# A change to a kernel

A Trainium2 kernel in raw Bass. Each change is traced through the code before it is run; then its result is given, and at the end why.

## The inputs

From the reference program:

~~~python
kernel_name = 'mk_audio_tower_d1_tok_audfeat768_r4_4eade9'
~~~

The reference program's inputs, by name, type and shape:

~~~text
x: float32 [128, 125, 192]
L0_tok_gamma: float32 [192]
L0_tok_beta: float32 [192]
L0_tok_w: float32 [192]
L0_tok_b: float32 [1]
L0_attn_w_qkv: float32 [192, 2304]
L0_attn_w_out: float32 [768, 192]
L0_attn_b_out: float32 [192]
L0_ffn_shared_gate: float32 [192, 384]
L0_ffn_shared_up: float32 [192, 384]
L0_ffn_shared_down: float32 [384, 192]
L0_ffn_routed_gate: float32 [3, 192, 384]
L0_ffn_routed_up: float32 [3, 192, 384]
L0_ffn_routed_down: float32 [3, 384, 192]
L0_ffn_router_w: float32 [192, 3]
L0_ffn_routing_bias: float32 [3]
~~~

## The kernel

This version passes the check below. Parts that the changes do not touch are left out, as marked.

~~~python
from contextlib import ExitStack
import concourse.bass as bass
from concourse import mybir
ALU = mybir.AluOpType
ACT = mybir.ActivationFunctionType
F32 = mybir.dt.float32
F32R = mybir.dt.float32r
I16 = mybir.dt.int16
AX_X = mybir.AxisListType.X
LN_EPS = 1e-5
HEADS = 12
DH = 64
TOPK = 2
class Group:
# ... lines 15 to 21 left out
    def index(self):
        return self.count(1, 0)
def wait(eng, sem, g, per, k):
    v = g.count(per, k)
    if not isinstance(v, int) or v > 0:
        eng.wait_ge(sem, v)
def wait_apart(eng, sem, g, per, k, passed):
    wait(eng, sem, g, per, k)
    eng.sem_inc(passed, 1)
def audio_tower_kernel(nc, x, gamma, beta, tok_w, tok_b, w_qkv, w_out, b_out, sh_gate, sh_up, sh_down,
                       rt_gate, rt_up, rt_down, router_w, routing_bias, out):
    B, N, D = x.shape
    KEEP = int(N * 0.7)
    GB = 4
    NG = B // GB
    TOK = GB * KEEP
    NT = 3
    TT = TOK // NT
    D1 = 128
    D2 = D - D1
    INNER = HEADS * DH
    E = rt_gate.shape[0]
    NE = E + 1
    I = sh_gate.shape[1]
    IC = I // 128
    HC = NE * IC
    QK = 2 * INNER // 128
    OC = INNER // 128
    HU = 4
    UNITS = GB * HEADS // HU
    PH = HEADS // 2
    VH = INNER // 2
    VW = DH + 1
    NPR = QK + 2 * GB
    WC = 3 * INNER + NE * 2 * I
    PIECE = 768
    NPQ = 3 * INNER // PIECE
# ... lines 59 to 61 left out
    PAIRS = [(b, t) for b in range(GB) for t in range(NT)
             if b * KEEP < (t + 1) * TT and (b + 1) * KEEP > t * TT]
    NP = len(PAIRS)
    with ExitStack() as ctx:
        def sb(name, shape, dt=F32):
            return ctx.enter_context(nc.sbuf_tensor(name, shape, dt))
        def sem(name):
            return ctx.enter_context(nc.semaphore(name))
        w_hi = sb("w_hi", [128, 2, WC], F32R)
# ... lines 71 to 77 stand in the diff
        gw = sb("gw", [128, D])
        brow = sb("brow", [128, D])
        wrow = sb("wrow", [128, D])
        bias_o = sb("bias_o", [128, D])
# ... lines 82 to 93 stand in the diff
        h = sb("h", [TT, NT, D])
        hb = sb("hb", [TT, NT, D])
        h2 = sb("h2", [TT, NT, D])
        acc = sb("acc", [TT, NT, D])
        xn = sb("xn", [TT, NT, D])
        xs = sb("xs", [TT, NT, 3 * 128], F32R)
        lst = sb("lst", [TT, NT, 6])
        lmv = sb("lmv", [TT, NT, 2])
        lrs = sb("lrs", [TT, NT])
        xT = sb("xT", [128, 3, TOK], F32R)
        yT = sb("yT", [128, 3, TOK], F32R)
# ... lines 105 to 111 left out
        mx = sb("mx", [KEEP, 2, HU])
        rsum = sb("rsum", [KEEP, 2, HU])
        o = sb("o", [KEEP, GB * PH, 2 * DH])
        hT = sb("hT", [128, HC, TOK])
        th = sb("th", [128, 2, TOK])
# ... lines 117 to 122 stand in the diff
        keep = sb("keep", [TT, NT, E])
        den = sb("den", [TT, NT, 2])
        rden = sb("rden", [TT, NT])
        cw = sb("cw", [TT, NT, E])
# ... lines 127 to 134 stand in the diff
            xt_pe xev_a xev_d prj prj_a prj_d
# ... lines 136 to 145 stand in the diff
        block = ctx.enter_context(nc.Block())
        @block.sync
        def _(sp):
            def bcast(dst, src, done):
                sp.dma_start(dst[:, :], src.partition_broadcast(128)).then_inc(S[done], 16)
# ... lines 151 to 180 left out
            sp.dma_start(score0[:, 1:2], tok_b.partition_broadcast(128)).then_inc(S["ld_const"], 16)
            load_piece(0)
# ... lines 183 to 194 stand in the diff
                             rt_down[e].rearrange("(c p) d -> p c d", p=128)).then_inc(S["ld_small"], 16)
            sp.wait_ge(S["sel"], 2)
            load_x(Group(None, 1))
            for k in range(NPQ, NPW):
# ... lines 199 to 211 left out
            sp.wait_ge(S["st_out"], 16 * NG)
        @block.tensor
        def _(pe):
            mm = nc.tensor.matmul
            def rank_rows(g):
# ... lines 217 to 230 stand in the diff
                    dst = ps[0:TT, 2, t * D:(t + 1) * D] if t < NT - 1 else ps[0:TT, 3, 0:D]
                    for n in mine:
                        last = mm(dst, mask[:, n, :], xt[:, PAIRS[n][0], :], start=(n == mine[0]), stop=(n == mine[-1]))
                    if t >= NT - 2:
                        last.then_inc(S["sel"], 1)
            def to_features(banks, done):
                for k in range(3):
                    for t in range(NT):
                        last = mm(ps[:, banks[k], t * TT:(t + 1) * TT], xs[:, t, 128 * k:128 * (k + 1)].bitcast(F32),
                                  ident[0:TT, 0:TT], start=True, stop=True, is_transpose=True)
                    last.then_inc(done, 1)
            def tokens_to_features(g):
                wait(pe, S["x_hi"], g, 1, 1)
# ... lines 244 to 250 stand in the diff
                    bk = GU0 + n % 4
                    if n < 4:
# ... lines 253 to 259 stand in the diff
                            pe.wait_ge(S["w_his"], k + 1)
                            pe.wait_ge(S["w_los_d"], k + 1)
                    if n < QK:
                        dst = bank(bk, 128, TOK)
# ... lines 264 to 266 left out
                    for k, (hl, wc, xk) in enumerate(TERMS):
                        w = half[hl]
                        if n < QK:
                            last = mm(dst, w[:, wc, 128 * n:128 * (n + 1)], xT[:, xk, :], start=(k == 0), stop=(k == 4))
                        else:
                            c0 = 2 * INNER + VH * f
# ... lines 273 to 284 stand in the diff
                r = DH * (u % 2)
                for i, (b, c) in enumerate(pairs_of(u)):
                    last = mm(ps[0:KEEP, u % 2, i * KEEP:(i + 1) * KEEP], qk[r:r + DH, c, KEEP * b:KEEP * (b + 1)],
                              qk[r:r + DH, QK // 2 + c, KEEP * b:KEEP * (b + 1)], start=True, stop=True)
# ... lines 289 to 297 stand in the diff
                              start=True, stop=True, is_transpose=True)
# ... lines 299 to 304 stand in the diff
                    wait(pe, S["onm"], g, UNITS, u)
                for i, (b, c) in enumerate(pairs_of(u)):
                    last = mm(ps[0:KEEP, 3, i * VW:(i + 1) * VW], pT[:, u % 2, i, :], v1[:, b, 2 * c + u % 2, :],
                              start=True, stop=True)
                last.then_inc(S["pv_pe"], 1)
            def gate_up(g, c, projected):
                if c == 0:
                    wait(pe, S["yev_a"], g, 2, 2)
                    wait(pe, S["yev_d"], g, 1, 1)
                    if g.reg is None and g.off == 0:
# ... lines 315 to 322 stand in the diff
                    wait(pe, S["hts"], g, HC, c - 1)
                e, ic = divmod(c, IC)
                for up in range(2):
                    dst = bank(GU0 + 2 * (c % 2) + up, 128, TOK)
                    c0 = 3 * INNER + e * 2 * I + up * I + 128 * ic
                    for k, (hl, wc, xk) in enumerate(TERMS):
                        last = mm(dst, half[hl][:, wc, c0:c0 + 128], yT[:, xk, :], start=(k == 0), stop=(k == 4))
                    last.then_inc(S["up_pe" if up else "gate_pe"], 1)
            def down(g, n):
                t, pair = divmod(n, 2)
# ... lines 333 to 339 stand in the diff
                    for c in range(IC):
                        ex = 2 * pair + e
                        last = mm(ps[0:TT, GU0 + n % 4, D * e:D * (e + 1)], hT[:, ex * IC + c, TT * t:TT * (t + 1)],
                                  w_down[:, ex, c, :], start=(c == 0), stop=(c == IC - 1))
                last.then_inc(S["dn_pe"], 1)
            def out_to_features(g, c):
# ... lines 346 to 350 left out
                for b in range(GB):
                    last = mm(ps[:, c % 2, KEEP * b:KEEP * (b + 1)], o[:, b * PH + c, :],
                              ident[0:KEEP, 0:KEEP], start=True, stop=True, is_transpose=True)
                last.then_inc(S["ot_pe"], 1)
            def project_out(g, nxt):
                wait(pe, S["oev_a"], g, OC // 2, OC // 2)
                wait(pe, S["oev_d"], g, OC // 2, OC // 2)
# ... lines 358 to 364 stand in the diff
                        last = mm(dst, oT[:, c, TT * t:TT * (t + 1)], w_o[:, c, :], start=(c == 0), stop=(c == OC - 1))
                    if t >= NT - 2:
                        last.then_inc(S["wo_pe"], 1)
# ... lines 368 to 399 stand in the diff
                    if ffn and c + 1 < 2 * NT:
                        down(g + -1, c + 1)
                if nxt:
                    tokens_to_features(g + 1)
# ... lines 404 to 419 stand in the diff
            step(Group(None, NG - 2), True, True, False)
            step(Group(None, NG - 1), True, False, False)
            step(Group(None, NG), True, False, False, attn=False)
        @block.scalar
        def _(act):
            af = nc.scalar.activation
            def split_weights(k):
                loads = sum(3 if m < NPQ else 6 for m in range(k % 2, k + 1, 2))
                act.wait_ge(S[f"ld_w{k % 2}"], 16 * loads)
                af(w_hi[:, :, PIECE * k:PIECE * (k + 1)], stage[:, k % 2, :, :], ACT.Copy).then_inc(S["w_his"], 1)
# ... lines 430 to 435 left out
            def high_part_tokens(g):
                wait(act, S["x_norm"], g, 1, 1)
                wait(act, S["yt_pe"], g + -1, 3, 0)
                af(xs[:, :, 0:D], xn[:, :, :], ACT.Copy).then_inc(S["x_hi"], 1)
            def high_part_experts(g, nxt):
                wait(act, S["y_norm"], g, 1, 1)
# ... lines 442 to 447 stand in the diff
            def projected(g, n):
                wait(act, S["prj"], g, NPR, n + 1)
                if n < QK:
                    af(qk[:, n, :], bank(GU0 + n % 4, 128, TOK), ACT.Copy).then_inc(S["prj_a"], 1)
                else:
                    b, f = divmod(n - QK, 2)
                    af(v1[:, b, f * 6:f * 6 + 6, 0:DH],
                       bank(GU0 + n % 4, KEEP, VH).rearrange("q (a d) -> q a d", d=DH), ACT.Copy).then_inc(S["prj_a"], 1)
# ... lines 456 to 465 left out
            def tanh_gate(g, c):
                wait(act, S["gate_pe"], g, HC, c + 1)
                if c >= 2:
                    wait(act, S["hts"], g, HC, c - 1)
                af(th[:, c % 2, :], bank(GU0 + 2 * (c % 2), 128, TOK), ACT.Tanh, scale=0.5).then_inc(S["tanhs"], 1)
            def out_features(g, c):
                wait(act, S["ot_pe"], g, OC, c + 1)
                af(oT[:, c, :], bank(c % 2, 128, TOK), ACT.Copy).then_inc(S["oev_a"], 1)
            def router_exp(g):
                wait(act, S["rz"], g, 1, 1)
# ... lines 476 to 485 stand in the diff
                    copy_selected(g + 1)
                if attn:
                    out_features(g, 0)
                    out_features(g, 2)
                if nxt:
# ... lines 491 to 518 stand in the diff
            step(first, False, True, True)
            with act.Fori(1, NG - 2) as i:
# ... lines 521 to 525 left out
        def _(dve):
            v = nc.vector
            def split_low(k):
                dve.wait_ge(S["w_his"], k + 1)
                v.tensor_tensor(w_lo[:, :, PIECE * k:PIECE * (k + 1)], stage[:, k % 2, :, :],
                                w_hi[:, :, PIECE * k:PIECE * (k + 1)].bitcast(F32), ALU.subtract).then_inc(S["w_los_d"], 1)
            def score_stats(g):
                wait(dve, S["ld_x"], g, 16, 16)
# ... lines 534 to 553 stand in the diff
                wait(dve, S["f_rank"], g, 2 * GB, 2 * b)
                v.scalar_tensor_tensor(out=junk[:, 1, :], in0=row, scalar=s, in1=earlier[:, :], op0=ALU.is_equal,
                                       op1=ALU.mult, accum_out=rk[:, 1, b:b + 1]).then_inc(S["f_rank"], 1)
            def masks(g):
                wait(dve, S["f_rank"], g, 2 * GB, 2 * GB)
                v.tensor_tensor(rk[:, 2, :], rk[:, 0, :], rk[:, 1, :], ALU.add).then_inc(S["f_rk"], 1)
                wait(dve, S["f_rk"], g, 3, 1)
                v.tensor_scalar(rk[:, 3, :], rk[:, 2, :], float(KEEP), 4096.0, ALU.is_ge, ALU.mult).then_inc(S["f_rk"], 1)
                wait(dve, S["f_rk"], g, 3, 2)
                v.tensor_tensor(rk[:, 3, :], rk[:, 3, :], rk[:, 2, :], ALU.add).then_inc(S["f_rk"], 1)
                wait(dve, S["f_rk"], g, 3, 3)
                wait(dve, S["sel"], g, 2, 0)
                for b in range(GB):
                    mine = [n for n, (c, t) in enumerate(PAIRS) if c == b]
                    a, z_ = mine[0], mine[-1] + 1
                    v.tensor_scalar(mask[:, a:z_, :], place[:, a:z_, :], rk[:, 3, b:b + 1], None,
                                    ALU.is_equal).then_inc(S["f_mask"], 1)
# ... lines 571 to 576 left out
            def normalise(src, g, k, other, split):
# ... lines 578 to 580 left out
                for t in range(NT):
                    last = v.tensor_scalar(xn[:, t, :], src[:, t, :], lmv[:, t, 0:1], lrs[:, t:t + 1],
                                           ALU.subtract, ALU.mult)
                last.then_inc(S[k + "_norm"], 1)
            def features(dst, bk, src, g, done):
                wait(dve, src, g, 3, 2)
                v.tensor_copy(dst[:, 1, :], bank(bk, 128, TOK)).then_inc(done, 1)
            def projected(g, n):
                wait(dve, S["prj"], g, NPR, n + 1)
                if n < QK:
                    v.tensor_copy(qk[:, n, :], bank(GU0 + n % 4, 128, TOK)).then_inc(S["prj_d"], 1)
                else:
# ... lines 593 to 627 stand in the diff
                v.tensor_copy(oT[:, c, :], bank(c % 2, 128, TOK)).then_inc(S["oev_d"], 1)
            def combine(g, n):
                t, pair = divmod(n, 2)
                if n == 0:
                    wait(dve, S["cws"], g, 1, 1)
                    wait(dve, S["st_out"], g, 16, 0)
                wait(dve, S["dn_pe"], g, 2 * NT, n + 1)
                bk = ps[0:TT, GU0 + n % 4, :]
                a = acc[:, t, :]
                def mine(k):
                    wait(dve, S["comb"], g, CS, 4 * t + k)
                if pair == 0:
                    v.tensor_tensor(a, bk[:, 0:D], h2[:, t, :], ALU.add).then_inc(S["comb"], 1)
                    mine(1)
                    v.scalar_tensor_tensor(out=a, in0=bk[:, D:2 * D], scalar=cw[:, t, 0:1], in1=a, op0=ALU.mult,
                                           op1=ALU.add).then_inc(S["comb"], 1)
                else:
                    mine(2)
                    v.scalar_tensor_tensor(out=a, in0=bk[:, 0:D], scalar=cw[:, t, 1:2], in1=a, op0=ALU.mult,
                                           op1=ALU.add).then_inc(S["comb"], 1)
                    mine(3)
                    v.scalar_tensor_tensor(out=a, in0=bk[:, D:2 * D], scalar=cw[:, t, 2:3], in1=a, op0=ALU.mult,
                                           op1=ALU.add).then_inc(S["comb"], 1)
            def residual(g):
                wait(dve, S["hbs"], g, 1, 1)
                wait(dve, S["wo_pe"], g, 2, 1)
                v.tensor_tensor(h2[:, 0:2, :], ps[0:TT, 1, 0:2 * D].rearrange("q (t d) -> q t d", t=2), hb[:, 0:2, :],
                                ALU.add).then_inc(S["h2s"], 1)
# ... lines 656 to 665 stand in the diff
                wait(dve, S["rone"], g, 1, 1)
                v.reciprocal(pr[:, :, :], ez[:, :, :]).then_inc(S["rprob"], 1)
            def router_share(g):
                wait(dve, S["rkeep"], g, 4, 4)
# ... lines 670 to 677 stand in the diff
                        router_share(g + -1)
                    if not attn and s == 0:
# ... lines 680 to 690 stand in the diff
                if nxt:
                    wait(dve, S["hev"], g + 1, 2, 2)
# ... lines 693 to 699 left out
                if ffn:
                    combine(g + -1, 2)
                if attn:
# ... lines 703 to 714 stand in the diff
                    features(xT, 3, S["xt_pe"], g + 1, S["xev_d"])
                if nxt2:
                    score_dots(g + 2)
                if attn:
# ... lines 719 to 738 stand in the diff
                                   op1=ALU.add, accum_out=score0[:, 0:1]).then_inc(S["c_bw"], 1)
# ... lines 740 to 746 stand in the diff
            split_low(0)
            score_dots(first)
            split_low(1)
            dve.wait_ge(S["c_mask"], 2 + NP)
# ... lines 751 to 756 left out
            ln_stats(h, first, "x")
            normalise(h, first, "x", "y", first + -1)
# ... lines 759 to 770 stand in the diff
            step(Group(None, NG - 2), True, True, False)
            step(Group(None, NG - 1), True, False, False)
            step(Group(None, NG), True, False, False, attn=False)
        @block.gpsimd
        def _(pool):
            q = nc.gpsimd
# ... lines 777 to 782 stand in the diff
            pool.wait_ge(S["c_mask"], 1)
            q.affine_select(out=earlier[:, :], in_=earlier[:, :], compare_op=ALU.is_gt, fill=0.0, base=0,
                            pattern=[[-1, N]], channel_multiplier=1).then_inc(S["c_mask"], 1)
            for n, (b, t) in enumerate(PAIRS):
                q.iota(place[:, n, :], pattern=[[1, TT]], base=TT * t - KEEP * b,
# ... lines 788 to 807 stand in the diff
                wait(pool, S[k + "_hi"], g, 1, 1)
                q.tensor_tensor(xs[:, :, D:D + D2], xn[:, :, D1:D], xs[:, :, D1:D].bitcast(F32), ALU.subtract)
                q.tensor_tensor(xs[:, :, 2 * 128:3 * 128], xn[:, :, 0:D1], xs[:, :, 0:D1].bitcast(F32),
                                ALU.subtract).then_inc(S[k + "_lo"], 1)
# ... lines 812 to 822 left out
                q.tensor_tensor(cmp[:, :, 2], p1, p2, ALU.subtract).then_inc(S["rcmp"], 1)
                wait_apart(pool, S["rcmp"], g, 4, 1, S["passed_p"])
                q.tensor_scalar(cmp[:, :, 0:3], cmp[:, :, 0:3], 0.0, None, ALU.is_ge).then_inc(S["rcmp"], 1)
                wait_apart(pool, S["rcmp"], g, 4, 2, S["passed_p"])
                q.tensor_scalar(cmp[:, :, 3:6], cmp[:, :, 0:3], -1.0, 1.0, ALU.mult, ALU.add).then_inc(S["rcmp"], 1)
# ... lines 828 to 830 left out
                q.tensor_tensor(keep[:, :, 2], cmp[:, :, 1], cmp[:, :, 2], ALU.mult).then_inc(S["rcmp"], 1)
                wait_apart(pool, S["rcmp"], g, 4, 4, S["passed_p"])
                q.tensor_scalar(keep[:, :, :], keep[:, :, :], -1.0, 1.0, ALU.mult, ALU.add).then_inc(S["rkeep"], 1)
                wait(pool, S["rkeep"], g, 4, 1)
                q.tensor_tensor(keep[:, :, :], keep[:, :, :], pr[:, :, :], ALU.mult).then_inc(S["rkeep"], 1)
                wait(pool, S["rkeep"], g, 4, 2)
                q.tensor_tensor(den[:, :, 0], keep[:, :, 0], keep[:, :, 1], ALU.add).then_inc(S["rkeep"], 1)
                wait(pool, S["rkeep"], g, 4, 3)
                q.tensor_tensor(den[:, :, 1], den[:, :, 0], keep[:, :, 2], ALU.add).then_inc(S["rkeep"], 1)
# ... lines 840 to 842 left out
            def split_low(k):
                pool.wait_ge(S["w_his"], k + 1)
                q.tensor_tensor(w_lo[:, :, PIECE * k:PIECE * (k + 1)], stage[:, k % 2, :, :],
                                w_hi[:, :, PIECE * k:PIECE * (k + 1)].bitcast(F32), ALU.subtract).then_inc(S["w_los_p"], 1)
            def step(g, ffn, nxt, nxt2, attn=True):
                if ffn:
                    router_pick(g + -1)
                if nxt:
# ... lines 851 to 857 stand in the diff
                    residual_bias(g + 1)
# ... lines 859 to 869 stand in the diff
            step(first, False, True, True)
# ... lines 871 to 890 left out
    for i, (shape, dtype) in enumerate(_OUTS):
# ... lines 892 to 896 left out
~~~

## The check

Each version is built for the chip and then run in the instruction-level simulator with its race detector on. The run must end, and the outputs must be finite and agree with the reference within bounds. A version can fail by a data race, a semaphore race, a deadlock, NaN or inf, wrong values, a read of memory that it has not written, or a refusal by the build. The simulator fills memory that was never written with NaN and refuses most reads of bytes that still belong to an earlier tile.

## Change 1, to the kernel above

~~~diff
--- before.py
+++ after.py
@@ -71,7 +71,7 @@
         w_lo = sb("w_lo", [128, 2, WC], F32R)
         w_down = sb("w_down", [128, NE, IC, D])
         w_o = sb("w_o", [128, OC, D])
-        w_router = sb("w_router", [128, 2, E])
+        w_router = sb("w_router", [128, E, D])
         ident = sb("ident", [128, 128])
         earlier = sb("earlier", [N, N])
         place = sb("place", [N, NP, TT], I16)
@@ -82,12 +82,14 @@
         bias_r = sb("bias_r", [128, E])
         score0 = sb("score0", [128, 2])
         neg_half = sb("neg_half", [128, GB])
+        eps = sb("eps", [128, GB])
         xt = sb("xt", [N, GB, D])
         xc = sb("xc", [N, GB, D])
         bst = sb("bst", [N, GB, 6])
         mv = sb("mv", [N, GB, 2])
         rstd = sb("rstd", [N, GB])
-        score = sb("score", [N, 2, GB])
+        neg_mean = sb("neg_mean", [N, GB])
+        score = sb("score", [N, 3, GB])
         junk = sb("junk", [N, 2, N])
         rk = sb("rk", [N, 4, GB])
         mask = sb("mask", [N, NP, TT])
@@ -117,6 +119,7 @@
         stage = hT[:, :, :].rearrange("p c n -> p (c n)")[:, 0:4 * PIECE].rearrange(
             "p (r a n) -> p r a n", r=2, a=2)
         z = sb("z", [TT, NT, E])
+        rjunk = sb("rjunk", [TT, E, D])
         ez = sb("ez", [TT, NT, E])
         pr = sb("pr", [TT, NT, E])
         cmp = sb("cmp", [TT, NT, 6])
@@ -127,8 +130,8 @@
         ps = ctx.enter_context(nc.psum_tensor("ps", [128, 8, 512], F32))
         GU0 = 4
         names = """ld_const ld_bias ld_w0 ld_w1 ld_x st_out ld_small
-            c_ident c_mask c_ones c_neg c_gw c_bw c_s0 w_his w_los_d w_los_p
-            f_bn f_aggr f_eps f_rstd f_xc f_dot f_score f_bc f_rank f_rk f_mask
+            c_ident c_mask c_ones c_neg c_gw c_bw c_s0 c_rw w_his w_los_d w_los_p
+            f_bn f_aggr f_negmu f_eps f_rstd f_xc f_dot f_scale f_score f_bc f_rank f_rk f_mask
             sel hev hbs
             x_bn x_aggr x_eps x_rstd x_norm x_hi x_lo
             y_bn y_aggr y_eps y_rstd y_norm y_hi y_lo
@@ -136,10 +139,16 @@
             s_pe smax ssub sexp t_pe pte pv_pe orec onm ot_pe oev_a oev_d wo_pe h2s
             yt_pe yev_a yev_d gate_pe up_pe tanhs silus hts dn_pe comb
             passed_d passed_p
-            rt_pe rz rexp rone rprob rcmp rkeep rden_s cws""".split()
+            rdot rz rexp rone rprob rcmp rkeep rden_s cws""".split()
         S = {n: sem("s_" + n) for n in names}
         def bank(k, parts, cols):
             return ps[0:parts, k, 0:cols]
+        DVE_OUT = [n for n in range(NPR) if n % 4 == 3]
+        ACT_OUT = [n for n in range(NPR) if n % 4 != 3]
+        def copied(eng, g, n):
+            d, a = sum(m <= n for m in DVE_OUT), sum(m <= n for m in ACT_OUT)
+            wait(eng, S["prj_a"], g, len(ACT_OUT), a)
+            wait(eng, S["prj_d"], g, len(DVE_OUT), d)
         TERMS = [("lo", 0, 0), ("hi", 0, 2), ("lo", 1, 1), ("hi", 1, 1), ("hi", 0, 0)]
         half = {"hi": w_hi, "lo": w_lo}
         CS = 4 * NT
@@ -183,12 +192,11 @@
             load_piece(1)
             bcast(bias_o, b_out, "ld_bias")
             bcast(bias_r, routing_bias, "ld_bias")
+            sp.dma_start(rjunk[:, :, :].rearrange("q e d -> q (e d)"),
+                         router_w.rearrange("d e -> (d e)").partition_broadcast(TT)).then_inc(S["ld_bias"], 16)
             for k in range(2, NPQ):
                 load_piece(k)
             sp.dma_start(w_o[:, :, :], w_out.rearrange("(c p) d -> p c d", p=128)).then_inc(S["ld_small"], 16)
-            sp.dma_start(w_router[:, 0, :], router_w[0:D1, :]).then_inc(S["ld_small"], 16)
-            sp.dma_start(w_router[0:D2, 1, :], router_w[D1:D, :]).then_inc(S["ld_small"], 16)
-            sp.dma_start(w_router[D2:2 * D2, 1, :], router_w[D1:D, :]).then_inc(S["ld_small"], 16)
             sp.dma_start(w_down[:, 0, :, :], sh_down.rearrange("(c p) d -> p c d", p=128)).then_inc(S["ld_small"], 16)
             for e in range(E):
                 sp.dma_start(w_down[:, e + 1, :, :],
@@ -217,14 +225,15 @@
                 wait(pe, S["f_score"], g, 1, 1)
                 wait(pe, S["xev_d"], g + -1, 1, 1)
                 for b in range(GB):
-                    last = mm(ps[0:N, 3, b * N:(b + 1) * N], score[:, 1, b:b + 1].to_broadcast([N, N]),
+                    last = mm(ps[0:N, 3, b * N:(b + 1) * N], score[:, 2, b:b + 1].to_broadcast([N, N]),
                               ident[0:N, 0:N], start=True, stop=True, is_transpose=True)
                 last.then_inc(S["f_bc"], 1)
-            def select(g):
-                wait(pe, S["f_mask"], g, GB, GB)
-                wait(pe, S["ld_x"], g, 16, 16)
-                wait(pe, S["pte"], g, UNITS, 0)
-                for t in range(NT):
+            def select(g, tiles):
+                if 0 in tiles:
+                    wait(pe, S["f_mask"], g, GB, GB)
+                    wait(pe, S["ld_x"], g, 16, 16)
+                    wait(pe, S["pte"], g, UNITS, 0)
+                for t in tiles:
                     if t == NT - 1:
                         wait(pe, S["onm"], g, UNITS, 0)
                     mine = [n for n, (b, u) in enumerate(PAIRS) if u == t]
@@ -244,7 +253,7 @@
                 wait(pe, S["x_lo"], g, 1, 1)
                 wait(pe, S["oev_a"], g, OC // 2, 0)
                 to_features((2, 3, 0), S["xt_pe"])
-            def project(g, rows):
+            def project(g, rows, experts):
                 wait(pe, S["xev_a"], g, 2, 2)
                 wait(pe, S["xev_d"], g, 1, 1)
                 for n in range(NPR):
@@ -253,7 +262,10 @@
                         wait(pe, S["comb"], g + -2, CS, CS)
                     else:
                         m = n - 4
-                        wait(pe, S["prj_a" if m % 2 == 0 else "prj_d"], g, NPR // 2, m // 2 + 1)
+                        if m in DVE_OUT:
+                            wait(pe, S["prj_d"], g, len(DVE_OUT), DVE_OUT.index(m) + 1)
+                        else:
+                            wait(pe, S["prj_a"], g, len(ACT_OUT), ACT_OUT.index(m) + 1)
                     if g.reg is None and g.off == 0:
                         k = min(n * 128 // PIECE, NPQ - 1)
                         if n in (0, PIECE // 128, QK):
@@ -273,12 +285,14 @@
                             last = mm(dst, xT[:, xk, KEEP * b:KEEP * (b + 1)], w[:, wc, c0:c0 + VH],
                                       start=(k == 0), stop=(k == 4))
                     last.then_inc(S["prj"], 1)
-                    if n == 5 and rows is not None:
+                    if n == 6 and rows is not None:
                         rank_rows(rows)
+                    if n == 15 and experts is not None:
+                        experts_to_features(experts)
             def scores(g, u):
                 if u == 0:
-                    wait(pe, S["prj_a"], g, NPR // 2, NPR // 2)
-                    wait(pe, S["prj_d"], g, NPR // 2, NPR // 2)
+                    copied(pe, g, QK - 1)
+                    wait(pe, S["yev_d"], g + -1, 1, 1)
                     wait(pe, S["yev_a"], g + -1, 2, 2)
                 if u >= 2:
                     wait(pe, S["ssub"], g, UNITS, u - 1)
@@ -289,9 +303,7 @@
                 last.then_inc(S["s_pe"], 1)
             def transpose_p(g, u):
                 wait(pe, S["sexp"], g, UNITS, u + 1)
-                if u == 0:
-                    wait(pe, S["rz"], g + -1, 1, 1)
-                else:
+                if u > 0:
                     wait(pe, S["pte"], g, UNITS, u)
                 for k in range(HU):
                     last = mm(ps[0:KEEP, 2, k * KEEP:(k + 1) * KEEP], p[:, u % 2, k, :], ident[0:KEEP, 0:KEEP],
@@ -299,6 +311,8 @@
                 last.then_inc(S["t_pe"], 1)
             def weigh_v(g, u, ranked=False):
                 wait(pe, S["pte"], g, UNITS, u + 1)
+                if u == 0:
+                    copied(pe, g, NPR - 1)
                 if u == 0 and ranked:
                     wait(pe, S["f_rank"], g + 1, 2 * GB, 2 * GB)
                 if u > 0:
@@ -315,8 +329,7 @@
                         pe.wait_ge(S["w_his"], NPW)
                         pe.wait_ge(S["w_los_p"], NPW - NPQ)
                 if c == 0 and projected:
-                    wait(pe, S["prj_a"], g + 1, NPR // 2, NPR // 2)
-                    wait(pe, S["prj_d"], g + 1, NPR // 2, NPR // 2)
+                    copied(pe, g + 1, NPR - 1)
                 if c == 0 and not projected:
                     wait(pe, S["comb"], g, CS, 0)
                 if c >= 2:
@@ -333,7 +346,7 @@
                 if n == 0:
                     wait(pe, S["hts"], g, HC, HC)
                     if g.reg is None and g.off == 0:
-                        pe.wait_ge(S["ld_small"], 16 * (4 + NE))
+                        pe.wait_ge(S["ld_small"], 16 * (1 + NE))
                 if n >= 4:
                     wait(pe, S["comb"], g, CS, 2 * (n - 3))
                 for e in range(2):
@@ -358,7 +371,7 @@
                 if nxt:
                     wait(pe, S["xev_a"], g + 1, 2, 1)
                 if g.reg is None and g.off == 0:
-                    pe.wait_ge(S["ld_small"], 16 * (4 + NE))
+                    pe.wait_ge(S["ld_small"], 16 * (1 + NE))
                 for t in range(NT):
                     dst = ps[0:TT, 1, t * D:(t + 1) * D] if t < NT - 1 else ps[0:TT, 2, 0:D]
                     for c in range(OC):
@@ -368,32 +381,25 @@
             def experts_to_features(g):
                 wait(pe, S["y_hi"], g, 1, 1)
                 wait(pe, S["y_lo"], g, 1, 1)
-                to_features((0, 2, 1), S["yt_pe"])
-            def router(g):
-                wait(pe, S["yev_a"], g, 2, 2)
-                wait(pe, S["yev_d"], g, 1, 1)
-                for t in range(NT):
-                    for k, (yk, wk) in enumerate(((2, 0), (1, 1), (0, 0))):
-                        last = mm(ps[0:TT, 2, 4 * t:4 * t + E],
-                                  yT[:, yk, TT * t:TT * (t + 1)].bitcast(F32),
-                                  w_router[:, wk, :], start=(k == 0), stop=(k == 2))
-                last.then_inc(S["rt_pe"], 1)
+                to_features((2, 0, 1), S["yt_pe"])
             def step(g, ffn, nxt, nxt2, attn=True):
                 for s in range(UNITS + 1):
                     if attn and s < UNITS:
                         scores(g, s)
-                    if ffn and s < UNITS:
-                        gate_up(g + -1, s, attn)
+                    if ffn and s >= 1:
+                        gate_up(g + -1, s - 1, attn)
                     if attn and s >= 1:
                         transpose_p(g, s - 1)
                     if attn and s >= 2:
                         weigh_v(g, s - 2, nxt)
+                if nxt:
+                    select(g + 1, range(NT - 1))
+                if attn:
+                    weigh_v(g, UNITS - 1)
                 if ffn:
                     down(g + -1, 0)
-                if attn:
-                    weigh_v(g, UNITS - 1)
-                if nxt:
-                    select(g + 1)
+                if nxt:
+                    select(g + 1, [NT - 1])
                 for c in range(OC):
                     if attn:
                         out_to_features(g, c)
@@ -404,16 +410,15 @@
                 if attn:
                     project_out(g, nxt)
                 if nxt:
-                    project(g + 1, g + 2 if nxt2 else None)
-                if attn:
+                    project(g + 1, g + 2 if nxt2 else None, g)
+                elif attn:
                     experts_to_features(g)
-                    router(g)
             pe.wait_ge(S["c_ident"], 2)
             first = Group(None)
             rank_rows(first)
-            select(first)
+            select(first, range(NT))
             tokens_to_features(first)
-            project(first, first + 1)
+            project(first, first + 1, None)
             step(first, False, True, True)
             with pe.Fori(1, NG - 2) as i:
                 step(Group(i), True, True, True)
@@ -442,6 +447,11 @@
                 if nxt:
                     wait(act, S["xt_pe"], g + 1, 3, 3)
                 af(xs[:, :, 0:D], xn[:, :, :], ACT.Copy).then_inc(S["y_hi"], 1)
+            def centre(g):
+                wait(act, S["f_negmu"], g, 1, 1)
+                wait(act, S["f_dot"], g, GB, 0)
+                for b in range(GB):
+                    af(xc[:, b, :], xt[:, b, :], ACT.Identity, bias=neg_mean[:, b:b + 1]).then_inc(S["f_xc"], 1)
             def features(dst, k, bk, src, g, done):
                 wait(act, src, g, 3, k + 1)
                 af(dst[:, k, :], bank(bk, 128, TOK), ACT.Copy).then_inc(done, 1)
@@ -476,10 +486,10 @@
                 af(ez[:, :, :], z[:, :, :], ACT.Exp, scale=-1.0).then_inc(S["rexp"], 1)
             def step(g, ffn, nxt, nxt2, attn=True):
                 for s in range(UNITS + 1):
+                    if ffn and s >= 1:
+                        tanh_gate(g + -1, s - 1)
                     if attn and s < UNITS:
                         exponentials(g, s)
-                    if ffn and s < UNITS:
-                        tanh_gate(g + -1, s)
                     if attn and s >= 1:
                         copy_pT(g, s - 1)
                 if nxt:
@@ -491,28 +501,37 @@
                     high_part_tokens(g + 1)
                 if attn:
                     out_features(g, 4)
+                if nxt2:
+                    centre(g + 2)
                 if nxt:
                     features(xT, 0, 2, S["xt_pe"], g + 1, S["xev_a"])
                     features(xT, 2, 0, S["xt_pe"], g + 1, S["xev_a"])
-                    for n in range(0, 6, 2):
+                    for n in ACT_OUT[0:5]:
                         projected(g + 1, n)
                 if attn:
                     high_part_experts(g, nxt)
                 if nxt:
-                    for n in range(6, NPR, 2):
+                    for n in ACT_OUT[5:12]:
                         projected(g + 1, n)
                 if attn:
-                    features(yT, 0, 0, S["yt_pe"], g, S["yev_a"])
+                    features(yT, 0, 2, S["yt_pe"], g, S["yev_a"])
                     features(yT, 2, 1, S["yt_pe"], g, S["yev_a"])
+                if nxt:
+                    for n in ACT_OUT[12:]:
+                        projected(g + 1, n)
+                if attn:
                     router_exp(g)
             first = Group(None)
-            for k in range(NPQ):
+            split_weights(0)
+            centre(first)
+            for k in range(1, NPQ):
                 split_weights(k)
             copy_selected(first)
             high_part_tokens(first)
+            centre(first + 1)
             features(xT, 0, 2, S["xt_pe"], first, S["xev_a"])
             features(xT, 2, 0, S["xt_pe"], first, S["xev_a"])
-            for n in range(0, NPR, 2):
+            for n in ACT_OUT:
                 projected(first, n)
             for k in range(NPQ, NPW):
                 split_weights(k)
@@ -534,20 +553,26 @@
                 for b in range(GB):
                     v.bn_stats(bst[:, b, :], xt[:, b, :]).then_inc(S["f_bn"], 1)
                 wait(dve, S["f_bn"], g, GB, GB)
-                wait_apart(dve, S["f_xc"], g, GB, 0, S["passed_d"])
+                wait_apart(dve, S["f_eps"], g, 1, 0, S["passed_d"])
                 for b in range(GB):
                     v.bn_aggr(mv[:, b, :], bst[:, b, :]).then_inc(S["f_aggr"], 1)
+                wait(dve, S["f_aggr"], g, GB, GB)
+                wait(dve, S["f_xc"], g, GB, 0)
+                v.tensor_scalar(neg_mean[:, :], mv[:, :, 0], -1.0, None, ALU.mult).then_inc(S["f_negmu"], 1)
             def score_dots(g):
                 for b in range(GB):
                     wait(dve, S["f_xc"], g, GB, b + 1)
                     v.tensor_tensor_reduce(out=xc[:, b, :], in0=xc[:, b, :], in1=gw[0:N, :], scale=1.0, scalar=0.0,
                                            op0=ALU.mult, op1=ALU.add, accum_out=score[:, 0, b:b + 1]).then_inc(S["f_dot"], 1)
                 wait(dve, S["f_dot"], g, GB, GB)
-                v.tensor_scalar(score[:, 1, :], score[:, 0, :], score0[0:N, 0:1], None, ALU.add).then_inc(S["f_score"], 1)
+                wait(dve, S["f_rstd"], g, 1, 1)
+                v.tensor_tensor(score[:, 1, :], score[:, 0, :], rstd[:, :], ALU.mult).then_inc(S["f_scale"], 1)
+                wait(dve, S["f_scale"], g, 1, 1)
+                v.tensor_scalar(score[:, 2, :], score[:, 1, :], score0[0:N, 0:1], None, ALU.add).then_inc(S["f_score"], 1)
             def rank(g, b):
                 wait(dve, S["f_bc"], g, 1, 1)
                 row = ps[0:N, 3, b * N:(b + 1) * N]
-                s = score[:, 1, b:b + 1]
+                s = score[:, 2, b:b + 1]
                 wait(dve, S["f_rank"], g, 2 * GB, 2 * b - 1)
                 v.tensor_scalar(junk[:, 0, :], row, s, None, ALU.is_gt, ALU.add,
                                 accum_out=rk[:, 0, b:b + 1]).then_inc(S["f_rank"], 1)
@@ -593,35 +618,40 @@
                     b, f = divmod(n - QK, 2)
                     v.tensor_copy(v1[:, b, f * 6:f * 6 + 6, 0:DH],
                                   bank(GU0 + n % 4, KEEP, VH).rearrange("q (a d) -> q a d", d=DH)).then_inc(S["prj_d"], 1)
+            def row_max(g, u):
+                wait(dve, S["s_pe"], g, UNITS, u + 1)
+                v.tensor_reduce(mx[:, u % 2, :], bank(u % 2, KEEP, HU * KEEP).rearrange("q (a m) -> q a m", a=HU),
+                                AX_X, ALU.max).then_inc(S["smax"], 1)
             def shift_scores(g, u):
-                s = bank(u % 2, KEEP, HU * KEEP).rearrange("q (a m) -> q a m", a=HU)
-                m = mx[:, u % 2, :]
-                wait(dve, S["s_pe"], g, UNITS, u + 1)
-                v.tensor_reduce(m, s, AX_X, ALU.max).then_inc(S["smax"], 1)
                 wait(dve, S["smax"], g, UNITS, u + 1)
                 if u >= 2:
                     wait(dve, S["t_pe"], g, UNITS, u - 1)
-                v.tensor_tensor(p[:, u % 2, :, :], s, m.unsqueeze(2).to_broadcast([KEEP, HU, KEEP]),
+                v.tensor_tensor(p[:, u % 2, :, :], bank(u % 2, KEEP, HU * KEEP).rearrange("q (a m) -> q a m", a=HU),
+                                mx[:, u % 2, :].unsqueeze(2).to_broadcast([KEEP, HU, KEEP]),
                                 ALU.subtract).then_inc(S["ssub"], 1)
-            def normalise_out(g, u):
+            def row_sums(g, u):
                 wait(dve, S["pv_pe"], g, UNITS, u + 1)
                 s = bank(3, KEEP, HU * VW).rearrange("q (a d) -> q a d", a=HU)
-                r = rsum[:, u % 2, :]
-                v.reciprocal(r, s[:, :, DH]).then_inc(S["orec"], 1)
+                v.reciprocal(rsum[:, u % 2, :], s[:, :, DH]).then_inc(S["orec"], 1)
+            def normalise_out(g, u):
+                s = bank(3, KEEP, HU * VW).rearrange("q (a d) -> q a d", a=HU)
                 wait(dve, S["orec"], g, UNITS, u + 1)
                 if u == 0:
                     wait(dve, S["ot_pe"], g, OC, 0)
                 k = HU * (u // 2)
-                v.tensor_tensor(o[:, k:k + HU, DH * (u % 2):DH * (u % 2 + 1)], s[:, :, 0:DH], r.unsqueeze(2).to_broadcast([KEEP, HU, DH]),
+                v.tensor_tensor(o[:, k:k + HU, DH * (u % 2):DH * (u % 2 + 1)], s[:, :, 0:DH],
+                                rsum[:, u % 2, :].unsqueeze(2).to_broadcast([KEEP, HU, DH]),
                                 ALU.mult).then_inc(S["onm"], 1)
-            def hidden(g, c):
+            def gated(g, c):
                 wait(dve, S["tanhs"], g, HC, c + 1)
                 t = th[:, c % 2, :]
                 v.scalar_tensor_tensor(out=t, in0=t, scalar=1.0, in1=bank(GU0 + 2 * (c % 2), 128, TOK), op0=ALU.add,
                                        op1=ALU.mult).then_inc(S["silus"], 1)
+            def hidden(g, c):
                 wait(dve, S["silus"], g, HC, c + 1)
                 wait(dve, S["up_pe"], g, HC, c + 1)
-                v.scalar_tensor_tensor(out=hT[:, c, :], in0=t, scalar=0.5, in1=bank(GU0 + 2 * (c % 2) + 1, 128, TOK),
+                v.scalar_tensor_tensor(out=hT[:, c, :], in0=th[:, c % 2, :], scalar=0.5,
+                                       in1=bank(GU0 + 2 * (c % 2) + 1, 128, TOK),
                                        op0=ALU.mult, op1=ALU.mult).then_inc(S["hts"], 1)
             def out_features(g, c):
                 wait(dve, S["ot_pe"], g, OC, c + 1)
@@ -656,10 +686,17 @@
                 wait(dve, S["wo_pe"], g, 2, 2)
                 v.tensor_tensor(h2[:, 2, :], ps[0:TT, 2, 0:D], hb[:, 2, :], ALU.add).then_inc(S["h2s"], 1)
                 wait(dve, S["h2s"], g, 2, 2)
+            def router_dots(g, t):
+                for e in range(E):
+                    n = t * E + e
+                    wait(dve, S["rdot"], g, E * NT, n - E + 1)
+                    v.tensor_tensor_reduce(out=rjunk[:, e, :], in0=xn[:, t, :], in1=w_router[0:TT, e, :], scale=1.0,
+                                           scalar=0.0, op0=ALU.mult, op1=ALU.add,
+                                           accum_out=z[:, t, e:e + 1]).then_inc(S["rdot"], 1)
             def router_logits(g):
-                wait(dve, S["rt_pe"], g, 1, 1)
-                v.tensor_tensor(z[:, :, :], ps[0:TT, 2, 0:4 * NT].rearrange("q (t e) -> q t e", e=4)[:, :, 0:E],
-                                bias_r[0:TT, :].unsqueeze(1).to_broadcast([TT, NT, E]), ALU.add).then_inc(S["rz"], 1)
+                wait(dve, S["rdot"], g, E * NT, E * NT)
+                v.tensor_tensor(z[:, :, :], z[:, :, :], bias_r[0:TT, :].unsqueeze(1).to_broadcast([TT, NT, E]),
+                                ALU.add).then_inc(S["rz"], 1)
             def router_probs(g):
                 wait(dve, S["rexp"], g, 1, 1)
                 v.tensor_scalar(ez[:, :, :], ez[:, :, :], 1.0, None, ALU.add).then_inc(S["rone"], 1)
@@ -670,8 +707,6 @@
                 v.reciprocal(rden[:, :], den[:, :, 1]).then_inc(S["rden_s"], 1)
             def step(g, ffn, nxt, nxt2, attn=True):
                 for s in range(UNITS + 1):
-                    if attn and s < UNITS:
-                        shift_scores(g, s)
                     if attn and s == 1 and (g.reg is not None or g.off > 0):
                         router_probs(g + -1)
                     if attn and s == 4 and (g.reg is not None or g.off > 0):
@@ -680,11 +715,27 @@
                         router_probs(g + -1)
                         router_share(g + -1)
                     if attn and s >= 3:
+                        row_sums(g, s - 3)
+                    if ffn and s >= 2:
+                        gated(g + -1, s - 2)
+                    if attn and s >= 3:
                         normalise_out(g, s - 3)
-                    if ffn and s < UNITS:
-                        hidden(g + -1, s)
+                    if attn and s < UNITS:
+                        row_max(g, s)
+                    if ffn and s >= 2:
+                        hidden(g + -1, s - 2)
+                    if attn and s < UNITS:
+                        shift_scores(g, s)
+                if attn:
+                    row_sums(g, UNITS - 2)
+                if ffn:
+                    gated(g + -1, HC - 1)
                 if attn:
                     normalise_out(g, UNITS - 2)
+                if ffn:
+                    hidden(g + -1, HC - 1)
+                if attn:
+                    row_sums(g, UNITS - 1)
                     normalise_out(g, UNITS - 1)
                 if ffn:
                     combine(g + -1, 0)
@@ -703,12 +754,12 @@
                     out_features(g, 3)
                 if ffn:
                     combine(g + -1, 3)
+                if ffn:
+                    combine(g + -1, 4)
+                if attn:
+                    out_features(g, 5)
                 if nxt2:
                     score_stats(g + 2)
-                if ffn:
-                    combine(g + -1, 4)
-                if attn:
-                    out_features(g, 5)
                 if ffn:
                     combine(g + -1, 5)
                 if nxt:
@@ -719,20 +770,33 @@
                     residual(g)
                     ln_stats(h2, g, "y")
                 if nxt:
-                    projected(g + 1, 1)
                     projected(g + 1, 3)
                 if attn:
                     normalise(h2, g, "y", "x", g + 1 if nxt else g)
-                if nxt:
-                    for n in range(5, NPR, 2):
-                        projected(g + 1, n)
-                        if nxt2 and n in (7, 9, 11, 13):
-                            rank(g + 2, (n - 7) // 2)
-                        if nxt2 and n == 15:
-                            masks(g + 2)
-                if attn:
-                    features(yT, 2, S["yt_pe"], g, S["yev_d"])
+                    router_dots(g, 0)
+                    router_dots(g, 1)
+                if nxt:
+                    projected(g + 1, 7)
+                if attn:
+                    router_dots(g, 2)
+                if nxt2:
+                    rank(g + 2, 0)
+                    rank(g + 2, 1)
+                if nxt:
+                    projected(g + 1, 11)
+                if attn:
                     router_logits(g)
+                if nxt2:
+                    rank(g + 2, 2)
+                    rank(g + 2, 3)
+                if nxt:
+                    projected(g + 1, 15)
+                if attn:
+                    features(yT, 0, S["yt_pe"], g, S["yev_d"])
+                if nxt2:
+                    masks(g + 2)
+                if nxt:
+                    projected(g + 1, 19)
             dve.wait_ge(S["ld_const"], 16 * 4)
             v.tensor_tensor(gw[:, :], gw[:, :], wrow[:, :], ALU.mult).then_inc(S["c_gw"], 1)
             v.tensor_tensor_reduce(out=brow[:, :], in0=brow[:, :], in1=wrow[:, :], scale=1.0, scalar=0.0, op0=ALU.mult,
@@ -740,7 +804,11 @@
             dve.wait_ge(S["c_bw"], 1)
             v.tensor_tensor(score0[:, 0:1], score0[:, 0:1], score0[:, 1:2], ALU.add).then_inc(S["c_s0"], 1)
             first = Group(None)
-            dve.wait_ge(S["ld_bias"], 32)
+            dve.wait_ge(S["ld_bias"], 48)
+            for e in range(E):
+                v.tensor_copy(w_router[0:TT, e, :], rjunk[:, :, :].rearrange("q e d -> q (e d)")
+                              .rearrange("q (d e) -> q d e", e=E)[:, :, e]).then_inc(S["c_rw"], 1)
+            dve.wait_ge(S["c_rw"], E)
             dve.wait_ge(S["c_gw"], 1)
             dve.wait_ge(S["c_s0"], 1)
             score_stats(first)
@@ -759,12 +827,12 @@
             score_stats(first + 1)
             features(xT, 3, S["xt_pe"], first, S["xev_d"])
             score_dots(first + 1)
-            for n in range(1, NPR, 2):
+            for n in DVE_OUT:
                 projected(first, n)
-                if n in (7, 9, 11, 13):
-                    rank(first + 1, (n - 7) // 2)
-                if n == 15:
-                    masks(first + 1)
+                if n == 11:
+                    for b in range(GB):
+                        rank(first + 1, b)
+            masks(first + 1)
             step(first, False, True, True)
             with dve.Fori(1, NG - 2) as i:
                 step(Group(i), True, True, True)
@@ -777,6 +845,7 @@
             q.memset(ident[:, :], 0.0).then_inc(S["c_ident"], 1)
             q.memset(earlier[:, :], 1.0).then_inc(S["c_mask"], 1)
             q.memset(neg_half[:, :], -0.5).then_inc(S["c_neg"], 1)
+            q.memset(eps[:, :], LN_EPS).then_inc(S["c_neg"], 1)
             pool.wait_ge(S["c_ident"], 1)
             q.affine_select(out=ident[:, :], in_=ident[:, :], compare_op=ALU.not_equal, fill=1.0, base=0,
                             pattern=[[-1, 128]], channel_multiplier=1).then_inc(S["c_ident"], 1)
@@ -788,20 +857,16 @@
                        channel_multiplier=0).then_inc(S["c_mask"], 1)
             for b in range(GB):
                 q.memset(v1[:, b, :, DH], 1.0).then_inc(S["c_ones"], 1)
-            pool.wait_ge(S["c_neg"], 1)
-            def score_norm(g):
-                wait_apart(pool, S["f_aggr"], g, GB, GB, S["passed_p"])
-                q.tensor_scalar(rstd[:, :], mv[:, :, 1], LN_EPS, None, ALU.add).then_inc(S["f_eps"], 1)
+            pool.wait_ge(S["c_neg"], 2)
+            def score_rstd(g):
+                wait(pool, S["f_aggr"], g, GB, GB)
+                wait(pool, S["f_scale"], g, 1, 0)
+                q.tensor_tensor(rstd[:, :], mv[:, :, 1], eps[0:N, 0:GB], ALU.add).then_inc(S["f_eps"], 1)
                 wait(pool, S["f_eps"], g, 1, 1)
                 q.tensor_tensor(rstd[:, :], rstd[:, :], neg_half[0:N, 0:GB], ALU.pow).then_inc(S["f_rstd"], 1)
-                wait(pool, S["f_rstd"], g, 1, 1)
-                wait_apart(pool, S["f_dot"], g, GB, 0, S["passed_p"])
-                for b in range(GB):
-                    q.tensor_scalar(xc[:, b, :], xt[:, b, :], mv[:, b, 0:1], rstd[:, b:b + 1], ALU.subtract,
-                                    ALU.mult).then_inc(S["f_xc"], 1)
             def ln_rstd(g, k):
-                wait_apart(pool, S[k + "_aggr"], g, NT, NT, S["passed_p"])
-                q.tensor_scalar(lrs[:, :], lmv[:, :, 1], LN_EPS, None, ALU.add).then_inc(S[k + "_eps"], 1)
+                wait(pool, S[k + "_aggr"], g, NT, NT)
+                q.tensor_tensor(lrs[:, :], lmv[:, :, 1], eps[0:TT, 0:NT], ALU.add).then_inc(S[k + "_eps"], 1)
                 wait(pool, S[k + "_eps"], g, 1, 1)
                 q.tensor_tensor(lrs[:, :], lrs[:, :], neg_half[0:TT, 0:NT], ALU.pow).then_inc(S[k + "_rstd"], 1)
             def low_part(g, k):
@@ -851,7 +916,7 @@
                     ln_rstd(g + 1, "x")
                     low_part(g + 1, "x")
                 if nxt2:
-                    score_norm(g + 2)
+                    score_rstd(g + 2)
                 if attn:
                     ln_rstd(g, "y")
                 if nxt:
@@ -859,11 +924,11 @@
                 if attn:
                     low_part(g, "y")
             first = Group(None)
-            score_norm(first)
-            pool.wait_ge(S["ld_bias"], 32)
+            score_rstd(first)
+            pool.wait_ge(S["ld_bias"], 48)
             ln_rstd(first, "x")
             low_part(first, "x")
-            score_norm(first + 1)
+            score_rstd(first + 1)
             residual_bias(first)
             for k in range(NPQ, NPW):
                 split_low(k)
~~~

### Trace

1. The hunks, in order.
- Buffers: `w_router` becomes [128,E,D]. New: `eps`, `neg_mean`, `rjunk`. `score` grows to 3 columns.
- Names: add `c_rw`, `f_negmu`, `f_scale`, `rdot`; drop `rt_pe`. Add `DVE_OUT`, `ACT_OUT` and `copied`.
- sync: one broadcast of router_w into `rjunk` on `ld_bias`; three `ld_small` loads are removed.
- tensor: `score[:,2]` is transposed; `select` is split by tiles; `project` hosts `experts_to_features` after n=15; transposes go to banks 2,0,1; the router matmul is removed; gate_up runs one trip later.
- scalar: `centre`, a new order, a 15-of-20 copy share.
- vector: `neg_mean`, rescaled score, split softmax/FFN helpers, `router_dots` on `xn`, a new tail order, `w_router` copies.
- gpsimd: `eps`, `score_rstd`, `ln_rstd` by tensor_tensor, `ld_bias` 48.

2. Counts. QK=12, GB=4, so NPR=20. DVE_OUT = 3,7,11,15,19 (5); ACT_OUT has 15. Does n wait for the right copy? n=4 takes m=0, the ACT copy, count 1; n=7 takes m=3, DVE count 1; n=19 takes m=15, DVE count 4. Bank GU0+n%4 matches. `copied(g, QK-1)` gives d=3, a=9, which is all of qk; `copied(NPR-1)` gives 5 and 15. These agree.

3. Load counts. `ld_small` now gets w_o (1) plus w_down for NE experts: `16 * (1 + NE)` matches both PE waits. `ld_bias` gets three DMAs: 48 in both printed waits. The full count is waited, as the Trainium skill's DMA page demands.

4. `w_router` contents. `rjunk` flat holds (d e); `[:, :, e]` of the "q (d e)" view is column e over d. `dve.wait_ge(S["c_rw"], E)` follows the copies. The old sum of chunks 2, 1, 0 gave (high + low)·W = xn·W, so the values are equivalent.

5. Score chain. `centre` waits f_negmu and f_dot at the previous total before overwriting `xc`; `score_dots` waits f_xc b+1, then f_dot and f_rstd, then f_scale. `neg_mean` is rewritten only after f_xc. `rstd` is rewritten only after f_scale, and `mv` after f_eps. (x−mean)·gw, times rstd, plus score0 is the same formula. `eps` is written on Pool, and `pool.wait_ge(S["c_neg"], 2)` covers it. Every edge here has a wait.

6. Banks for the new transposes (2,0,1). Bank 2: project_out t=2, read by `residual`; y_norm and then y_hi come later. Bank 0: xT part 2, and `project` waits xev_a 2. Reads: ACT yT 0 from bank 2 and yT 2 from bank 1; DVE yT 1 from bank 0 with count 2. The next step's `scores` u=0 waits yev_d 1 and yev_a 2 of g−1, before transpose_p uses bank 2. The removed rz wait is therefore replaced.

7. Does the shifted loop hang? Trip s=5: PE runs scores(5), gate_up(4), transpose_p(4), weigh_v(3). gate_up(4) waits hts 3, that is hidden(2), on DVE at s=4. weigh_v(3) needs normalise_out(2), on DVE at s=5 behind gated(3), whose tanh_gate(3) ran on ACT at s=4. exponentials(5) needs shift_scores(5), behind hidden(3), whose gate_up(3) ran on PE at s=4. End: gated(11) needs gate_up(11) at s=12, which waits hts 10 = hidden(9), done at s=11; weigh_v(11) needs normalise_out(10), which precedes row_sums(11) on DVE. With attn False the same order holds. No cycle.

8. Tail order. ACT `centre(g+2)` needs score_stats(g+2), on DVE after out_features(5); PE reaches out_to_features(5) without ACT's later work. rank(g+2) needs rank_rows at n=6, before DVE's projected(11). experts_to_features after n=15 needs DVE copy 11 and y_hi, issued on ACT after copy 5. DVE then does 15, yT, masks, 19. This progresses. Split select: tiles 0,1 wait pte, tile 2 waits onm of all 12 units; weigh_v(11) stands between. Good.

9. Split helpers on DVE. `mx[u%2]` is rewritten after s_pe(u), which follows ssub u−1, so shift_scores(u−2) is complete. `rsum` follows pv_pe, which follows onm. `th` follows hts. These close.

10. `router_dots`, its writes. rjunk[e]: waits rdot n−E+1, so n=3 waits 1 within the group; the previous writer three instructions back is complete. z: the previous reader is ACT's exp, and `router_probs` on DVE waited rexp in this step at s==1. `router_logits` waits E*NT = 9.

11. `router_dots`, its read of `xn`. The order in the step is
`normalise(h2, g, "y", "x", g + 1 if nxt else g)`
`router_dots(g, 0)`.
normalise writes xn[:,0,:], xn[:,1,:], xn[:,2,:] on DVE and ends with `last.then_inc(S[k + "_norm"], 1)`. Is y_norm waited on DVE before `in0=xn[:, t, :]`? The only wait in router_dots is rdot: for t=0, n=0,1,2 it asks for −2,−1,0 beyond the earlier groups' total, already met by the previous group's dots, and for the first group nothing at all. normalise's end and router_dots' body are both printed in full; neither waits on y_norm, rz or anything later than the writes. From n=3 the rdot wait implies dot 0 is complete, so xn[:,1] and xn[:,2] are covered; xn[:,0] is not.

12. Does queue order on one engine close it? The Trainium skill's Vector page says the DRAIN is not a data-visibility fence and does not make a same-engine read-after-write safe; it also measured one intervening op as removing the stale read on silicon. Here two other writes lie between. The discipline of the kernel bears on the detector: `rank` waits `2 * b - 1` merely to rewrite junk[:,0,:], a write two instructions back on DVE, and router_dots waits for rjunk three back. `combine` uses `mine(k)`, and `residual` closes with `wait(dve, S["h2s"], g, 2, 2)` for its own later reads. So same-engine accesses, even at that distance, are ordered by semaphores everywhere else. The xn[:,0,:] read stands unordered in every attn step.

13. Old readers of xn (ACT `high_part_experts`, Pool `low_part`) ran on other engines behind y_norm; only the new DVE reader lacks it.

14. Weighing. Counts, banks, ordering across engines and the loop shift all close. The one open edge is normalise's write of xn[:,0,:] against router_dots(g,0), unordered on every schedule. The values would probably come right, so the race detector is the expected first failure: a data race.

Verdict before the run: it fails with a data race (chance of passing: 13 in 100).

### Result

The version failed with a data race.

~~~text
RaceCondition: Single-core race (core 0)
READ(xn) without proper synchronization with prior op WRITE(xn) which is DVE instruction #183, but this READ is only synchronized with DVE instructions through #181.
Prior Instruction I-3724 : DVE TensorScalarPtr wait:S[s_x_lo]>=2 out=[dt.float32@xn_set:[[576, 116], [1, 192]]] in=[dt.float32@h2_set:[[576, 116], [1, 192]], dt.float32@lmv_set:[[6, 116], [1, 1]], dt.float32@lrs_set:[[3, 116], [1, 1]]] op0=AluOpType.subtract reverse0=False op1=AluOpType.mult reverse1=False apply_transpose=False is_tensor_scalar_addr=False is_scalar_tensor_tensor=False is_tensor_tensor_scan=False negate_second_output=False 
Current Instruction I-3727 : DVE TENSOR_TENSOR_REDUCE out=[dt.float32@rjunk_set:[[576, 116], [1, 192]], dt.float32@z_set:[[9, 116], [1, 1]]] in=[dt.float32@xn_set:[[576, 116], [1, 192]], dt.float32@w_router_set:[[576, 116], [1, 192]], 0, 1] isa_opcode=174 verify=True op_name=TENSOR_TENSOR_REDUCE rd1_en=True subdim=0 shape=CustomDveShape.TTSS imm2=0.0 row=1 perf_max=0 stateful=False 
~~~

## Trying a fix

Step 11 found it: instruction #183, I-3724, is the `normalise` write of `xn[:, 0, :]`; I-3727 is the first dot's read, synchronized only through #181. Neither carries a wait on `y_norm`. One DVE wait before `router_dots(g, 0)` covers all three slices.

~~~diff
--- before.py
+++ after.py
@@ -774,4 +774,5 @@
                 if attn:
                     normalise(h2, g, "y", "x", g + 1 if nxt else g)
+                    wait(dve, S["y_norm"], g, 1, 1)
                     router_dots(g, 0)
                     router_dots(g, 1)
~~~

The last of the three writes increments `y_norm`, and DVE now waits for that before any dot. The increment precedes the wait on the same queue and the count is one per group, so no cycle arises. The later `xn` rewrite already follows the wait for `E * NT` dots in `router_logits`. What remains is a second fault behind the first, in the tail of the step or in later groups, which the stopped run did not clear; the printed counts there close. Chance of passing: 82 in 100.

The patched version passed the check.

The run confirms the repair in the simulator; the patched version was not run on a chip. The wait cures the ordering: all three `xn` writes are now complete before dot 0. Dot 0 reads only `xn[:, 0, :]` yet now waits for tiles 1 and 2 too. An increment on tile 0's write would be narrower, but would change the counts of `y_norm`. No part of the change is undone.

## Why change 1 failed

The rule, from the message, is that DVE queue order alone does not order a read after a write. In the kernel before the change, the printed readers of `xn` on ScalarE and GPSIMD stood behind `x_norm` or `y_norm`, or behind `x_hi` or `y_hi`, and the router read `yT`.

On a chip the skill's Vector page measured stale same-engine reads, and found that one intervening DVE op removed them. Two stand here, so likely only the checker objects (not run).

The trace in hindsight. The forecast was right. Step 11 decided it: it set the sole wait of `router_dots` beside the `xn` writes, and the message bears it out.

Step 12's "ordered by semaphores everywhere else" reaches past the printed lines, since parts of `normalise` and the body of `ln_stats` are left out; it was not needed. Step 8 also rests partly on the left-out opening of `out_to_features`.

The patched version passes with only the `y_norm` wait added, so the counts, the moved banks, the split helpers and the shifted loop of steps 2 to 10 run clean in the check. Step 14's guess that the values "would probably come right" remains not run for the failing version.

To carry over. When a change moves a consumer onto the engine that produces its data, check that an explicit drain stands between, or that it waits for an increment that comes only after the write is complete: for example the producer's own, or one of a later compute instruction on that engine, as the `rdot` wait does from the fourth dot on. The old reader's wait sat on another engine, and queue order on the Vector engine does not satisfy the check.
